# A change to a kernel

A Trainium2 kernel in Tile for eight cores. Each change is traced through the code before it is run; then its result is given, and at the end why.

## The kernel

This version passes the check below.

~~~python
import numpy as np
import ml_dtypes
from concourse import mybir, bass
F = mybir.dt.float32
B = mybir.dt.bfloat16
U32 = mybir.dt.uint32
I32 = mybir.dt.int32
A = mybir.ActivationFunctionType
O = mybir.AluOpType
E = 7
QADD = (1, 1)
ORDER = """
fill:t fill:t fill:t fill:t fill:t fill:t fill:t fill:t fill:t fill:t fill:t fill:t fill:t fill:t fill:t fill:t bn1:v
TxT:t bn0:v sgw:t fill:t fill:t ag1:v exT:s fill:t sg:v misc2:g ag0:v fill:t fill:t vpe:v nmean:v lgt:t misc:g fill:t
fill:t lga1:v Twk:t lga0:v pow:g Twd:t fill:t ewk1:v fill:t ewd:s fill:t fill:t xn0:v fill:t ewk0:s ewq0:g fill:t
xn1:v Txn0:t ewq1:v Txn1:t lgb1:v exn0:s fill:t lgb0:v fill:t fill:t mx1:v fill:t exn1:s mx0:v qp00:t ix1:v ix0:v
lat1:t esb:v qp10:t qe00:v elat1:s bes:t qe10:s lat2:t qp01:t ees:v lat0:t qp11:t sqq00:g elat2:s elat0:v qe01:s kp1:t
nm2:v nm3:v oneh:v kp0:t qe11:s xm2:v L1b:t nm4:v sqq10:g sqq01:s es:v L131:t nm0:v onef0:v onef1:v L120:t qc0:v
sqq11:s L130:t L121:t qs1:g ke10:s nm1:v nrq1:t nm6:v xm0:v ke01:s nrq0:t nm5:v wvo1:t xm6:v sqk10:s xm4:v L100:t
sqk01:v L110:t ke11:s ewvo1:v L140:t ke00:s qc1:g L160:t ks1:v L111:t sqk11:s wvo0:t L151:t kc1:v sqk00:s L150:t
L141:t ewvo0:s kc0:v nrk0:t gelu0:s L161:t ka1:v qs0:g L101:t nrk1:t qa1:v gelu1:s m2010:t m2000:t table:s m2110:t
chk:v ks0:v m2111:t sc110:t sc113:t sc112:t ka0:v chm:t m2112:t qa0:g m2113:t chi:s sc111:t m2011:t ym11:v m2012:t
zero:s m2013:t ex112:s m2100:t ym01:v m2101:t ex111:s m2102:t dm12:v m2103:t ex110:s dm11:v sc003:t sc002:t ex113:s
ym10:v sc001:t dm10:g sc000:t m2001:t ex001:s dm13:v m2002:t m310:t ex003:s dm01:g m311:t ex002:s m2003:t dm03:g
sc102:t ex000:s ym00:v sc101:t sc100:t sc103:t dm02:g av01:t th1:s ex103:s dm00:v av03:t m300:t rec01:v gg1:v ex101:s
rec03:v av00:t nrm01:v ex100:s m301:t nrm03:v av02:t av13:t rec00:v ex102:s rec02:v nrm00:v tra03:t th0:s av10:t
rec13:v nrm02:v eat03:s av12:t gg0:v nrm13:s rec10:v tra00:t rec12:v tra02:t nrm10:v woo03:t tra01:t eat00:v eat02:s
av11:t nrm12:v eat01:s tra10:t rec11:v woo00:t tra12:t nrm11:v eat10:s woo01:t tra13:t eat12:s woo02:t tra11:t eat13:v
woo12:t fina0:v eat11:s woo13:t finb0:v woo10:t woo11:t fina1:v finb1:v
"""
BANK = dict(kv.split("=") for kv in """
warm=7 at00=1 at01=0 at02=7 at03=1 at10=1 at11=4 at12=0 at13=6 av00=6 av01=2 av02=5 av03=3 av10=3 av11=4 av12=6 av13=2
es=3 g=1 good=4 h0=5 h1=3 k00=1 k01=4 k10=2 k11=0 lat=1 lat2=4 norm=6 o0=5 o1=0 q00=0 q01=5 q10=2 q11=6 s000=3 s001=5
s002=2 s003=1 s100=1 s101=5 s102=0 s103=6 s110=6 s111=3 s112=2 s113=0 wd=1 wk=0 wvo0=7 wvo1=2 xT=0 xn=1 y0=7 y00=7
y01=5 y1=4 y10=4 y11=1
""".split())
def input_shard_spec():
    return {"L0_attn_x": (("core_a", "core_b", "hbm"), None, None)}
def _tables():
    inv = 1.0 / 10000.0 ** (np.arange(0, 64, 2, dtype=np.float32) / 64.0)
    fr = (np.arange(256, dtype=np.float32)[:, None] * inv[None, :].astype(np.float32)).T
    cos = np.tile(np.cos(fr), (4, 1))
    sin = np.tile(np.sin(fr), (4, 1))
    return np.concatenate([cos, sin, -sin], axis=1).astype(np.float32)
def kernel(tc, ins, outs):
    nc = tc.nc
    bf = ml_dtypes.bfloat16
    out = outs[0]
    x = ins["L0_attn_x"][0]
    wq, wkd, wku, wvu, wo = (ins["L0_attn_" + n] for n in ("wq", "w_kv_down", "w_k_up", "w_v_up", "wo"))
    gw, gb, w1, b1, w2, b2 = (ins["L0_ffn_" + n] for n in ("gate_w", "gate_b", "w1", "b1", "w2", "b2"))
    trig_d = nc.inline_tensor(_tables().astype(bf), name="trig")
    small = np.zeros((128, 16), np.float32)
    small[:, 0:8] = np.arange(8)[None, :]
    small[0:8, 8] = small[32:40, 8] = np.arange(8)
    small_d = nc.inline_tensor(small, name="small")
    with tc.sbuf_pool(name="sb", bufs=1) as sb, tc.psum_pool(name="pm", bufs=1) as pm, tc.manual_schedule():
        def T(shape, dt, name):
            return sb.tile(shape, dt, name=name)
        R = {}
        def op(name):
            def reg(fn):
                R[name] = fn
                return fn
            return reg
        psum = {}
        def P(name, dt=F):
            if name not in psum:
                psum[name] = pm.tile([128, 512 if dt == F else 1024], dt, name="p_" + name, tag="b" + BANK[name])
            return psum[name]
        def evac(e, dst, src):
            if e == "s":
                nc.scalar.activation(dst, src, A.Copy)
            else:
                nc.vector.tensor_copy(dst, src)
        ones = T([128, 256], B, "ones")
        nc.vector.memset(ones[:], 1.0)
        warm = T([128, 1], F, "warm")
        nc.scalar.activation(warm[:], ones[:, 0:1], A.Gelu)
        ident = T([128, 128], B, "ident")
        nc.gpsimd.affine_select(ident[:], ones[:, 0:128], pattern=[[1, 128]], base=0, channel_multiplier=-1,
                                compare_op=O.is_equal, fill=0.0)
        mhalf = T([128, 2], F, "mhalf")
        nc.gpsimd.memset(mhalf[:], -0.5)
        wvbd = T([128, 8, 128], B, "wvbd")
        nc.vector.memset(wvbd[:], 0.0)
        tri = T([128, 128], B, "tri")
        xt = T([128, 2, 128], B, "xt")
        nc.sync.dma_start(out=xt[:], in_=x.rearrange("(t p) d -> p t d", p=128))
        wku_n = T([128, 4, 2, 64], B, "wku_n")
        nc.scalar.dma_start(out=wku_n[:], in_=wku.rearrange("(i p c) l -> p i c l", i=4, c=2))
        gw_s = T([128, 8], B, "gw_s")
        nc.sync.dma_start(out=gw_s[:], in_=gw[:, :])
        wkd_n = T([64, 128], B, "wkd_n")
        nc.sync.dma_start(out=wkd_n[:], in_=wkd[:, :])
        wq_n = T([128, 1, 1024], B, "wq_n")
        nc.sync.dma_start_transpose(out=wq_n[:], in_=wq[:, :])
        gb_s = T([128, 8], B, "gb_s")
        nc.gpsimd.dma_start(out=gb_s[:], in_=gb.rearrange("(o e) -> o e", o=1).broadcast_to([128, 8]))
        small_s = T([128, 16], F, "small_s")
        nc.gpsimd.dma_start(out=small_s[:], in_=small_d[:, :])
        trig = T([128, 3, 256], B, "trig")
        nc.sync.dma_start(out=trig[:], in_=trig_d[:, :].rearrange("p (a t) -> p a t", a=3))
        woT = T([128, 8, 128], B, "woT")
        w1_s = [T([128, n, 512], B, f"w1_{o}") for o, n in ((0, 2), (2, 3), (5, 2))]
        for w, (o, n) in zip(w1_s, ((0, 2), (2, 3), (5, 2))):
            nc.sync.dma_start(out=w[:], in_=w1[1 + o:1 + o + n].rearrange("e d h -> d e h"))
            if o == 2:
                nc.sync.dma_start_transpose(out=woT[:], in_=wo[:, :])
        b1_s = T([40, 512], B, "b1_s")
        for r in (0, 32):
            nc.gpsimd.dma_start(out=b1_s[r:r + 8, :], in_=b1[:, :])
        wv4 = wvu.rearrange("(c two d) l -> two d c l", two=2, d=64)
        nc.sync.dma_start(out=wvbd[0:64, :, 0:64], in_=wv4[0])
        nc.sync.dma_start(out=wvbd[64:128, :, 64:128], in_=wv4[1])
        b2_s = T([8, 128], B, "b2_s")
        nc.sync.dma_start(out=b2_s[:], in_=b2[:, :])
        w2_s = [T([128, n, 4, 128], B, f"w2_{o}") for o, n in ((0, 4), (4, 3))]
        for w, (o, n) in zip(w2_s, ((0, 4), (4, 3))):
            nc.sync.dma_start(out=w[:], in_=w2[1 + o:1 + o + n].rearrange("e (p c) d -> p e c d", c=4))
        iota8 = small_s[:, 0:8]
        iotap = small_s[0:40, 8:9]
        lat1 = T([128, 2, 65], B, "lat1")
        pw = P("warm")
        @op("fill")
        def _(e):
            nc.tensor.matmul(pw[:, 0:128], lhsT=ones[:, 0:128], rhs=ones[:, 0:128], start=True, stop=True)
        st = T([128, 2, 6], F, "st")
        mv = T([128, 2, 2], F, "mv")
        rstd = T([128, 2], F, "rstd")
        vpe = T([128, 2], F, "vpe")
        nmean = T([128, 2], F, "nmean")
        xT = T([128, 2, 128], B, "xT")
        xn = T([128, 2, 128], B, "xn")
        xnT = T([128, 2, 128], B, "xnT")
        xnT2 = xnT[:].rearrange("p a b -> p (a b)")
        sg = T([128, 8], F, "sg")
        lg0 = T([128, 2, 8], F, "lg0")
        lg = T([128, 2, 8], F, "lg")
        latT = T([128, 2, 128], B, "latT")
        for t in range(2):
            op(f"bn{t}")(lambda e, t=t: nc.vector.bn_stats(st[:, t, :], xt[:, t, :]))
            op(f"ag{t}")(lambda e, t=t: nc.vector.bn_aggr(mv[:, t, :], st[:, t, :]))
            op(f"xn{t}")(lambda e, t=t: nc.vector.tensor_scalar(xn[:, t, :], xt[:, t, :], mv[:, t, 0:1], rstd[:, t:t + 1], op0=O.subtract, op1=O.mult))
            op(f"Txn{t}")(lambda e, t=t: nc.tensor.transpose(P("xn", B)[:, t * 128:(t + 1) * 128], xn[:, t, :], ident[:]))
            op(f"exn{t}")(lambda e, t=t: evac(e, xnT[:, t, :], P("xn", B)[:, t * 128:(t + 1) * 128]))
            op(f"lat{t}")(lambda e, t=t: nc.tensor.matmul(P("lat")[:, t * 128:(t + 1) * 128], lhsT=wdT[:], rhs=xnT[:, t, :], start=True, stop=True))
            op(f"elat{t}")(lambda e, t=t: evac(e, latT[:, t, :], P("lat")[:, t * 128:(t + 1) * 128]))
            op(f"lga{t}")(lambda e, t=t: nc.vector.scalar_tensor_tensor(lg0[:, t, :], sg[:], nmean[:, t:t + 1], P("g")[:, t * 8:t * 8 + 8], op0=O.mult, op1=O.add))
            op(f"lgb{t}")(lambda e, t=t: nc.vector.scalar_tensor_tensor(lg[:, t, :], lg0[:, t, :], rstd[:, t:t + 1], gb_s[:], op0=O.mult, op1=O.add))
        op("vpe")(lambda e: nc.vector.tensor_scalar(vpe[:], mv[:, :, 1], 1e-5, None, op0=O.add))
        op("pow")(lambda e: nc.gpsimd.tensor_tensor(rstd[:], vpe[:], mhalf[:], op=O.pow))
        op("nmean")(lambda e: nc.vector.tensor_scalar(nmean[:], mv[:, :, 0], -1.0, None, op0=O.mult))
        @op("misc")
        def _(e):
            nc.gpsimd.memset(lat1[:], 1.0)
            nc.gpsimd.affine_select(tri[:], ones[:, 0:128], pattern=[[1, 128]], base=0, channel_multiplier=-1,
                                    compare_op=O.is_ge, fill=0.0)
        @op("TxT")
        def _(e):
            for t in range(2):
                nc.tensor.transpose(P("xT", B)[:, t * 128:(t + 1) * 128], xt[:, t, :], ident[:])
        op("exT")(lambda e: evac(e, xT[:].rearrange("p a b -> p (a b)"), P("xT", B)[:, 0:256]))
        op("sgw")(lambda e: nc.tensor.matmul(P("g")[:, 16:24], lhsT=ones[:, 0:128], rhs=gw_s[:], start=True, stop=True))
        @op("lgt")
        def _(e):
            for t in range(2):
                nc.tensor.matmul(P("g")[:, t * 8:t * 8 + 8], lhsT=xT[:, t, :], rhs=gw_s[:], start=True, stop=True)
        op("sg")(lambda e: nc.vector.tensor_copy(sg[:], P("g")[:, 16:24]))
        wkT = [T([128, 2, 4, 32], B, f"wkT{a}") for a in range(2)]
        wqT = [T([128, 4, 128], B, f"wqT{gg}") for gg in range(2)]
        wdT = T([128, 128], B, "wdT")
        op("Twd")(lambda e: nc.tensor.transpose(P("wd", B)[:, 0:64], wkd_n[:], ident[0:64, 0:64]))
        op("ewd")(lambda e: evac(e, wdT[:].rearrange("p (n l) -> p n l", n=2), P("wd", B)[:, 0:64].unsqueeze(1).to_broadcast([128, 2, 64])))
        @op("Twk")
        def _(e):
            for i in range(4):
                for c in range(2):
                    for h in range(2):
                        r = slice(64 * h, 64 * h + 64)
                        nc.tensor.transpose(P("wk", B)[r, (2 * i + c) * 64:(2 * i + c + 1) * 64], wku_n[r, i, c], ident[r, r])
        for a in range(2):
            @op(f"ewk{a}")
            def _(e, a=a):
                for c in range(2):
                    evac(e, wkT[a][:].rearrange("d h i (y c) -> d c h i y", c=2)[:, c], P("wk", B)[:, 0:512].rearrange("d (i c h a y) -> d c a h i y", i=4, c=2, h=2, a=2)[:, c, a])
        def ew(e, gg):
            v = wq_n[:, 0, :].rearrange("d (i g f) -> d g f i", i=4, g=2)[:, gg].rearrange("d (k j) i -> d k i j", j=32)
            evac(e, wqT[gg][:].rearrange("d k (i j) -> d k i j", i=4), v)
        for gg in range(2):
            op(f"ewq{gg}")(lambda e, gg=gg: ew(e, gg))
        @op("lat2")
        def _(e):
            for t in range(2):
                nc.tensor.matmul(P("lat2")[:, t * 64:(t + 1) * 64], lhsT=xnT[:, t, :], rhs=wdT[:, 0:64], start=True, stop=True)
        op("elat2")(lambda e: evac(e, lat1[:, :, 0:64], P("lat2")[:, 0:128].rearrange("p (t l) -> p t l", t=2)))
        mx = T([128, 2, 8], F, "mx")
        ix = T([128, 2, 8], U32, "ix")
        es = T([128, 2], F, "es")
        esb = T([128, 2], B, "esb")
        onef = T([128, 2, 8], F, "onef")
        esbc = T([128, 256], B, "esbc")
        xmT = T([128, E, 256], B, "xmT")
        nmask = T([128, E, 256], B, "nmask")
        onehT = T([40, 2, 128], B, "onehT")
        onehT2 = onehT[:].rearrange("p a b -> p (a b)")
        for t in range(2):
            op(f"mx{t}")(lambda e, t=t: nc.vector.max(mx[:, t, :], lg[:, t, :]))
            op(f"ix{t}")(lambda e, t=t: nc.vector.max_index(ix[:, t, :], mx[:, t, :], lg[:, t, :]))
            op(f"onef{t}")(lambda e, t=t: nc.vector.tensor_scalar(onef[:, t, :], iota8, es[:, t:t + 1], None, op0=O.is_equal))
        op("esb")(lambda e: nc.vector.tensor_tensor(esb[:], ix[:, :, 0], ix[:, :, 1], op=O.max))
        op("es")(lambda e: nc.vector.tensor_copy(es[:], esb[:]))
        @op("bes")
        def _(e):
            for t in range(2):
                nc.tensor.matmul(P("es")[:, t * 128:(t + 1) * 128], lhsT=esb[:, t:t + 1].to_broadcast([128, 128]), rhs=ident[:], start=True, stop=True)
        op("ees")(lambda e: evac(e, esbc[:], P("es")[:, 0:256]))
        op("oneh")(lambda e: nc.vector.tensor_scalar(onehT2, esbc[0:40, :], iotap, None, op0=O.is_equal))
        eng = {"v": nc.vector, "g": nc.gpsimd}
        for x_ in range(E):
            op(f"nm{x_}")(lambda e, x_=x_: nc.vector.tensor_scalar(nmask[:, x_], esbc[:], float(x_ + 1), None, op0=O.is_equal))
        for o_, n_ in ((0, 2), (2, 2), (4, 2), (6, 1)):
            op(f"xm{o_}")(lambda e, o_=o_, n_=n_: eng[e].tensor_tensor(
                xmT[:, o_:o_ + n_, :], nmask[:, o_:o_ + n_, :], xnT2.unsqueeze(1).to_broadcast([128, n_, 256]), op=O.mult))
        qr, kr, qc, qs, kc, ks, kk, qq = ([T([128, 4, 2, 128], B, f"{n}{t}") for t in range(2)]
                                      for n in ("qr", "kr", "qc", "qs", "kc", "ks", "kk", "qq"))
        for n, w, src, r, c, s in (("q", wqT, xnT, qr, qc, qs), ("k", wkT, latT, kr, kc, ks)):
            for t in range(2):
                for gg in range(2):
                    def kproj(e, t=t):
                        for g2 in range(2):
                            for a in range(2):
                                for h in range(2):
                                    nc.tensor.matmul(P(f"k{t}{h}")[:, (g2 * 2 + a) * 128:(g2 * 2 + a + 1) * 128],
                                                     lhsT=wkT[a][64 * h:64 * h + 64, g2].rearrange("d i j -> d (i j)"),
                                                     rhs=latT[64 * h:64 * h + 64, t, :], start=True, stop=True, tile_position=(64 * h, 0))
                    def proj(e, n=n, w=w, src=src, t=t, gg=gg):
                        p = P(f"{n}{t}{gg}")
                        for g2 in range(2):
                            for a in range(2):
                                nc.tensor.matmul(p[:, (g2 * 2 + a) * 128:(g2 * 2 + a + 1) * 128],
                                                 lhsT=w[gg][:, 2 * g2 + a, :], rhs=src[:, t, :], start=True, stop=True)
                    def pev(e, n=n, r=r, t=t, gg=gg):
                        evac(e, r[t][:, 2 * gg:2 * gg + 2].rearrange("p g a t -> p (g a t)"), P(f"{n}{t}{gg}")[:])
                    if n == "q":
                        op(f"qp{t}{gg}")(proj)
                    elif gg == 0:
                        op(f"kp{t}")(kproj)
                    op(f"{n}e{t}{gg}")(pev)
                def rc(e, r=r, c=c, t=t):
                    cosb = trig[:, 0, t * 128:(t + 1) * 128]
                    eng[e].tensor_tensor(c[t][:].rearrange("p g a t -> p (g a) t"), r[t][:].rearrange("p g a t -> p (g a) t"),
                                         cosb.unsqueeze(1).to_broadcast([128, 8, 128]), op=O.mult)
                def rs(e, r=r, s=s, t=t):
                    sinb = trig[:, 1:3, t * 128:(t + 1) * 128]
                    eng[e].tensor_tensor(s[t][:, :, ::-1], r[t][:], sinb.unsqueeze(1).to_broadcast([128, 4, 2, 128]), op=O.mult)
                def ad(e, s=s, c=c, o=kk if n == "k" else qq, t=t):
                    eng[e].tensor_tensor(*(v[t][:].rearrange("p g a t -> p (g a t)") for v in (o, c, s)), op=O.add)
                op(f"{n}c{t}")(rc)
                op(f"{n}s{t}")(rs)
                op(f"{n}a{t}")(ad)
        w1v = [w[:].rearrange("d e (p c) -> d e c p", c=4) for w in w1_s]
        w1e = [w1v[0][:, 0], w1v[0][:, 1], w1v[1][:, 0], w1v[1][:, 1], w1v[1][:, 2], w1v[2][:, 0], w1v[2][:, 1]]
        b1v = b1_s[:].rearrange("e (p c) -> e c p", c=4)
        hT = T([128, 4, 256], B, "hT")
        done1 = [0, 0]
        for hh in range(2):
            def l1b(e):
                for j in range(2):
                    for h in range(2):
                        r = slice(32 * h, 32 * h + 8)
                        nc.tensor.matmul(P(f"h{h}")[:, j * 256:(j + 1) * 256], lhsT=b1v[r, 2 * h + j, :], rhs=onehT2[r],
                                         start=(done1[h] == 0 and j == 0), stop=(done1[h] == E and j == 1), tile_position=(32 * h, 0))
                for h in range(2):
                    done1[h] += 1
            op("L1b")(l1b)
            def l1(e, x_, hh):
                for j, c in enumerate((2 * hh, 2 * hh + 1)):
                    nc.tensor.matmul(P(f"h{hh}")[:, j * 256:(j + 1) * 256], lhsT=w1e[x_][:, c, :],
                                     rhs=xmT[:, x_],
                                     start=(done1[hh] == 0 and j == 0), stop=(done1[hh] == E and j == 1))
                done1[hh] += 1
            for x_ in range(E):
                op(f"L1{x_}{hh}")(lambda e, x_=x_, hh=hh: l1(e, x_, hh))
            op(f"gelu{hh}")(lambda e, hh=hh: nc.scalar.activation(hT[:, 2 * hh:2 * hh + 2, :].rearrange("p c t -> p (c t)"), P(f"h{hh}")[:], A.Gelu))
        op("table")(lambda e: nc.scalar.activation(warm[:], ones[:, 0:1], A.Exp))
        sq = {(n, t): T([128, 4, 2, 128], B, f"sq{n}{t}") for n in "qk" for t in range(2)}
        okn = T([128, 1], F, "okn")
        okj = T([128, 64], B, "okj")
        goodi = T([1, 1], I32, "goodi")
        onesf = T([128, 128], F, "onesf")
        ind4 = T([128, 4], B, "ind4")
        @op("misc2")
        def _(e):
            nc.gpsimd.memset(onesf[:], 1.0)
            nc.gpsimd.affine_select(ind4[:], ones[:, 0:4], pattern=[[-32, 4]], base=0, channel_multiplier=1, compare_op=O.is_ge, fill=0.0)
            nc.gpsimd.affine_select(ind4[:], ind4[:], pattern=[[32, 4]], base=31, channel_multiplier=-1, compare_op=O.is_ge, fill=0.0)
        for k_, (n, t) in enumerate(sq):
            src = (qr if n == "q" else kr)[t]
            for gg in range(2):
                def square(e, o=sq[n, t], src=src, gg=gg):
                    o, i = (v[:, 2 * gg:2 * gg + 2].rearrange("p g a t -> p (g a t)") for v in (o, src))
                    if e == "s":
                        nc.scalar.activation(o, i, A.Square)
                    else:
                        eng[e].tensor_tensor(o, i, i, op=O.mult)
                def norms(e, o=sq[n, t], k_=k_):
                    for g in range(4):
                        for a in range(2):
                            nc.tensor.matmul(P("norm")[:, 16 * k_ + 4 * g:16 * k_ + 4 * g + 4], lhsT=o[:, g, a, :], rhs=ind4[:],
                                             start=(a == 0), stop=(a == 1))
                op(f"sq{n}{t}{gg}")(square)
            op(f"nr{n}{t}")(norms)
        op("chk")(lambda e: nc.vector.scalar_tensor_tensor(okj[:], P("norm")[:, 0:64], 576.0, ones[:, 0:64], op0=O.is_le, op1=O.mult, accum_out=okn[:]))
        op("chm")(lambda e: nc.tensor.matmul(P("good")[0:1, 0:1], lhsT=okn[:], rhs=onesf[:, 0:1], start=True, stop=True))
        op("chi")(lambda e: evac(e, goodi[:], P("good")[0:1, 0:1]))
        @op("zero")
        def _(e):
            v = nc.values_load(goodi[0:1, 0:1], engines=[mybir.EngineType.Activation], min_val=0, max_val=128 * 64)
            begun = [p[:] for k, p in psum.items() if k[0] == "s"]
            with tc.If(v < 128 * 64):
                for k in [k.rearrange("p g a t -> p (g a t)") for k in (kk[0][:], kk[1][:])] + begun:
                    nc.scalar.activation(k, k, A.Copy, scale=0.0)
        PT = {}
        for qb, kb in ((0, 0), (1, 0), (1, 1)):
            for g in range(4):
                def sc(e, qb=qb, kb=kb, g=g):
                    n = 0
                    last = 1 if QADD[qb] else 3
                    for a in range(2):
                        for rhs in (qq[qb][:, g, a],) if QADD[qb] else (qc[qb][:, g, a], qs[qb][:, g, a]):
                            for i in range(4):
                                nc.tensor.matmul(P(f"s{qb}{kb}{i}")[:, g * 128:(g + 1) * 128], lhsT=kk[kb][32 * i:32 * i + 32, g, a, :],
                                                 rhs=rhs[32 * i:32 * i + 32], start=(n == 0), stop=(n == last),
                                                 tile_position=(32 * i, 0))
                            n += 1
                op(f"sc{qb}{kb}{g}")(sc)
            for i in range(4):
                PT[qb, kb, i] = T([128, 4, 128], B, f"e{qb}{kb}{i}")
                op(f"ex{qb}{kb}{i}")(lambda e, qb=qb, kb=kb, i=i: nc.scalar.activation(
                    PT[qb, kb, i][:].rearrange("p g q -> p (g q)"), P(f"s{qb}{kb}{i}")[:], A.Exp, scale=0.125))
                def dm(e, t):
                    if e == "v":
                        nc.vector.tensor_tensor(t[:], t[:], tri[:].unsqueeze(1).to_broadcast([128, 4, 128]), op=O.mult)
                    else:
                        nc.gpsimd.affine_select(t[:], t[:], pattern=[[0, 4], [1, 128]], base=0, channel_multiplier=-1,
                                                compare_op=O.is_ge, fill=0.0)
                if qb == kb:
                    op(f"dm{qb}{i}")(lambda e, t=PT[qb, kb, i]: dm(e, t))
        An = [T([128, 16, 64], B, f"An{t}") for t in range(2)]
        AT = [T([128, 8, 128], B, f"AT{t}") for t in range(2)]
        rl = [T([128, 16], F, f"rl{t}") for t in range(2)]
        wvo = T([128, 8, 128], B, "wvo")
        gg_ = [T([128, 128], F, f"g{t}") for t in range(2)]
        tmp = [T([128, 128], F, f"tmp{t}") for t in range(2)]
        mine = [T([128, 128], B, f"mine{t}") for t in range(2)]
        every = [T([n, 8, 256], B, f"every{k}") for k, n in enumerate((64, 32, 32))]
        for hh in range(2):
            def twvo(e, hh):
                for c in range(4):
                    nc.tensor.matmul(P(f"wvo{hh}")[:, c * 128:(c + 1) * 128], lhsT=wvbd[:, 4 * hh + c, :], rhs=woT[:, 4 * hh + c, :], start=True, stop=True)
            op(f"wvo{hh}")(lambda e, hh=hh: twvo(e, hh))
            op(f"ewvo{hh}")(lambda e, hh=hh: evac(e, wvo[:, 4 * hh:4 * hh + 4].rearrange("p c o -> p (c o)"), P(f"wvo{hh}")[:]))
        done_s = {}
        def av(qb, i, sfx=""):
            p = P(f"av{qb}{i}{sfx}")[:, 0:260].rearrange("p (g l) -> p g l", g=4)
            for g in range(4):
                for kb in range(qb + 1):
                    nc.tensor.matmul(p[:, g, :], lhsT=PT[qb, kb, i][:, g, :], rhs=lat1[:, kb, :], start=(kb == 0), stop=(kb == qb))
        def rec(qb, i, sfx=""):
            p = P(f"av{qb}{i}{sfx}")[:, 0:260].rearrange("p (g l) -> p g l", g=4)
            nc.vector.reciprocal(rl[qb][:, 4 * i:4 * i + 4], p[:, :, 64])
        def nrm(qb, i, e, sfx=""):
            p = P(f"av{qb}{i}{sfx}")[:, 0:260].rearrange("p (g l) -> p g l", g=4)
            if e == "v":
                nc.vector.tensor_tensor(An[qb][:, 4 * i:4 * i + 4, :], p[:, :, 0:64],
                                        rl[qb][:, 4 * i:4 * i + 4].unsqueeze(2).to_broadcast([128, 4, 64]), op=O.mult)
            else:
                for g in range(4):
                    nc.scalar.activation(An[qb][:, 4 * i + g, :], p[:, g, 0:64], A.Copy, scale=rl[qb][:, 4 * i + g:4 * i + g + 1])
        def tra(qb, i, sfx=""):
            for c in (2 * i, 2 * i + 1):
                nc.tensor.transpose(P(f"at{qb}{i}{sfx}", B)[:, (c % 2) * 128:(c % 2 + 1) * 128], An[qb][:, 2 * c:2 * c + 2, :].rearrange("p h l -> p (h l)"), ident[:])
        def eat(qb, i, e, sfx=""):
            evac(e, AT[qb][:, 2 * i:2 * i + 2].rearrange("p c t -> p (c t)"), P(f"at{qb}{i}{sfx}", B)[:, 0:256])
        def woo(qb, i, sfx=""):
            k = f"o{qb}{sfx}"
            n = done_s.get(k, 0)
            for j, c in enumerate((2 * i, 2 * i + 1)):
                nc.tensor.matmul(P(k)[:, 0:128], lhsT=AT[qb][:, c, :], rhs=wvo[:, c, :], start=(n == 0 and j == 0), stop=(n == 3 and j == 1))
            done_s[k] = n + 1
        def fina(t, sfx=""):
            nc.vector.tensor_tensor(tmp[t][:], P(f"o{t}{sfx}")[:, 0:128], gg_[t][:], op=O.mult)
        for qb in range(2):
            for i in range(4):
                op(f"av{qb}{i}")(lambda e, qb=qb, i=i: av(qb, i))
                op(f"rec{qb}{i}")(lambda e, qb=qb, i=i: rec(qb, i))
                op(f"nrm{qb}{i}")(lambda e, qb=qb, i=i: nrm(qb, i, e))
                op(f"tra{qb}{i}")(lambda e, qb=qb, i=i: tra(qb, i))
                op(f"eat{qb}{i}")(lambda e, qb=qb, i=i: eat(qb, i, e))
                op(f"woo{qb}{i}")(lambda e, qb=qb, i=i: woo(qb, i))
            op(f"fina{qb}")(lambda e, qb=qb: fina(qb))
            op(f"finb{qb}")(lambda e, qb=qb: eng[e].tensor_tensor(mine[qb][:], tmp[qb][:], xt[:, qb, :], op=O.add))
        ym = [T([128, E, 128], B, f"ym{t}") for t in range(2)]
        th = [T([128, 128], F, f"th{t}") for t in range(2)]
        for t in range(2):
            for hh, (o, n) in enumerate(((0, 4), (4, 3))):
                def m2(e, t=t, hh=hh, c=0, n=n):
                    nc.tensor.matmul(P(f"y{t}{hh}")[:, 0:n * 128].rearrange("p (e o) -> p e o", e=n), lhsT=hT[:, c, t * 128:(t + 1) * 128],
                                     rhs=w2_s[hh][:, :, c, :], start=(c == 0), stop=(c == 3))
                for c in range(4):
                    op(f"m2{t}{hh}{c}")(lambda e, f=m2, c=c: f(e, c=c))
                op(f"ym{t}{hh}")(lambda e, t=t, hh=hh, o=o, n=n: nc.vector.tensor_tensor(
                    ym[t][:, o:o + n, :], P(f"y{t}{hh}")[:, 0:n * 128].rearrange("p (e o) -> p e o", e=n),
                    onef[:, t, 1 + o:1 + o + n].unsqueeze(2).to_broadcast([128, n, 128]), op=O.mult))
            def m3(e, t, hh):
                if hh == 0:
                    nc.tensor.matmul(P(f"y{t}")[:, 0:128], lhsT=onehT[0:8, t, :], rhs=b2_s[:], start=True, stop=False)
                for x_ in (range(4), range(4, E))[hh]:
                    nc.tensor.matmul(P(f"y{t}")[:, 0:128], lhsT=ident[:], rhs=ym[t][:, x_, :], start=False, stop=(x_ == E - 1))
            for hh in range(2):
                op(f"m3{t}{hh}")(lambda e, t=t, hh=hh: m3(e, t, hh))
            op(f"th{t}")(lambda e, t=t: nc.scalar.activation(th[t][:], P(f"y{t}")[:, 0:128], A.Tanh))
            op(f"gg{t}")(lambda e, t=t: nc.vector.scalar_tensor_tensor(gg_[t][:], th[t][:], 1.0, P(f"y{t}")[:, 0:128], op0=O.add, op1=O.mult))
        def with_max(t):
            n = 128 * (t + 1)
            for h in range(16):
                i, g = h // 4, h % 4
                r = slice(32 * i, 32 * i + 32)
                ps = pm.tile([128, 512], F, name=f"fs{t}{h}", tag=f"b{h % 2}")
                for kb in range(t + 1):
                    terms = [(q[t][r, g, a, :], kk[kb][r, g, a, :])
                             for a in range(2) for q in ((qq,) if QADD[t] else (qc, qs))]
                    for j, (q, k) in enumerate(terms):
                        nc.tensor.matmul(ps[:, kb * 128:kb * 128 + 128], lhsT=q, rhs=k, start=(j == 0), stop=(j == len(terms) - 1),
                                         tile_position=(32 * i, 0))
                sc = T([128, 256], F, f"fsc{t}{h % 2}") if h < 2 else sc2[h % 2]
                m = T([128, 2], F, f"fm{t}{h % 2}") if h < 2 else m2_[h % 2]
                pe = T([128, 256], B, f"fp{t}{h % 2}") if h < 2 else pe2[h % 2]
                if h == 0:
                    sc2, m2_, pe2 = [sc], [m], [pe]
                elif h == 1:
                    sc2.append(sc), m2_.append(m), pe2.append(pe)
                nc.vector.tensor_copy(sc[:, 0:n], ps[:, 0:n])
                nc.gpsimd.affine_select(sc[:, n - 128:n], sc[:, n - 128:n], pattern=[[-1, 128]], base=0, channel_multiplier=1,
                                        compare_op=O.is_ge, fill=-3e38)
                nc.vector.tensor_reduce(m[:, 0:1], sc[:, 0:n], axis=mybir.AxisListType.X, op=O.max)
                nc.vector.tensor_scalar(m[:, 1:2], m[:, 0:1], -0.125, None, op0=O.mult)
                nc.scalar.activation(pe[:, 0:n], sc[:, 0:n], A.Exp, bias=m[:, 1:2], scale=0.125)
                pt = pm.tile([128, 1024], B, name=f"ft{t}{h}", tag=f"b{2 + h % 2}")
                for kb in range(t + 1):
                    nc.tensor.transpose(pt[:, kb * 128:kb * 128 + 128], pe[:, kb * 128:kb * 128 + 128], ident[:])
                for kb in range(t + 1):
                    nc.vector.tensor_copy(PT[t, kb, i][:, g, :], pt[:, kb * 128:kb * 128 + 128])
            for i in range(4):
                BANK[f"av{t}{i}f"], BANK[f"at{t}{i}f"], BANK[f"o{t}f"] = "4", "5", "6"
                av(t, i, "f"), rec(t, i, "f"), nrm(t, i, "v", "f"), tra(t, i, "f"), eat(t, i, "v", "f"), woo(t, i, "f")
            fina(t, "f")
            nc.gpsimd.tensor_tensor(mine[t][:], tmp[t][:], xt[:, t, :], op=O.add)
        def guard():
            v = nc.values_load(goodi[0:1, 0:1], engines=[mybir.EngineType.PE, mybir.EngineType.Activation, mybir.EngineType.DVE,
                                                         mybir.EngineType.Pool], min_val=0, max_val=128 * 64)
            with tc.If(v < 128 * 64):
                for t in range(2):
                    R[f"ka{t}"]("v")
                with_max(0)
                with_max(1)
        for o in ORDER.split():
            name, e = o.split(":")
            R[name](e)
        with tc.collective(replica_groups=[list(range(8))], shared_outs=[e[:] for e in every], sems=3) as cc:
            pieces = ((0, 0, 64), (1, 0, 32), (1, 32, 64))
            guard()
            for n, (t, a, b) in enumerate(pieces):
                cc.remote_dma_broadcast_einops(every[n][:], mine[t][2 * a:2 * b, :], remote_sem=cc.sems[n],
                                               repeat="R (q two) f -> S q R (two f)", sizes={"two": 2})
            for n, (t, a, b) in enumerate(pieces):
                cc.wait_inc(cc.sems[n], 16, acquire=[every[n][:]])
                (nc.scalar if n == 1 else nc.sync).dma_start(
                    out=out[:, t * 128 + 2 * a:t * 128 + 2 * b, :].rearrange("b (q two) d -> q b (two d)", two=2), in_=every[n][:])
~~~

## The check

Each version is built for the chip and then run in the instruction-level simulator with its race detector on. The run must end, and the outputs must be finite and agree with the reference within bounds. A version can fail by a data race, a semaphore race, a deadlock, NaN or inf, wrong values, a read of memory that it has not written, or a refusal by the build. The simulator fills memory that was never written with NaN and refuses most reads of bytes that still belong to an earlier tile. Tile gives a tile its slot at its first write; tiles of one tag take their slots in the order in which the code first writes them, while other ready work may be reordered; a deadlock over slots is found when the kernel is built.

## Change 1, to the kernel above

~~~diff
--- before.py
+++ after.py
@@ -11,21 +11,21 @@
 QADD = (1, 1)
 ORDER = """
 fill:t fill:t fill:t fill:t fill:t fill:t fill:t fill:t fill:t fill:t fill:t fill:t fill:t fill:t fill:t fill:t bn1:v
-TxT:t bn0:v sgw:t fill:t fill:t ag1:v exT:s fill:t sg:v misc2:g ag0:v fill:t fill:t vpe:v nmean:v lgt:t misc:g fill:t
-fill:t lga1:v Twk:t lga0:v pow:g Twd:t fill:t ewk1:v fill:t ewd:s fill:t fill:t xn0:v fill:t ewk0:s ewq0:g fill:t
-xn1:v Txn0:t ewq1:v Txn1:t lgb1:v exn0:s fill:t lgb0:v fill:t fill:t mx1:v fill:t exn1:s mx0:v qp00:t ix1:v ix0:v
-lat1:t esb:v qp10:t qe00:v elat1:s bes:t qe10:s lat2:t qp01:t ees:v lat0:t qp11:t sqq00:g elat2:s elat0:v qe01:s kp1:t
-nm2:v nm3:v oneh:v kp0:t qe11:s xm2:v L1b:t nm4:v sqq10:g sqq01:s es:v L131:t nm0:v onef0:v onef1:v L120:t qc0:v
-sqq11:s L130:t L121:t qs1:g ke10:s nm1:v nrq1:t nm6:v xm0:v ke01:s nrq0:t nm5:v wvo1:t xm6:v sqk10:s xm4:v L100:t
-sqk01:v L110:t ke11:s ewvo1:v L140:t ke00:s qc1:g L160:t ks1:v L111:t sqk11:s wvo0:t L151:t kc1:v sqk00:s L150:t
-L141:t ewvo0:s kc0:v nrk0:t gelu0:s L161:t ka1:v qs0:g L101:t nrk1:t qa1:v gelu1:s m2010:t m2000:t table:s m2110:t
-chk:v ks0:v m2111:t sc110:t sc113:t sc112:t ka0:v chm:t m2112:t qa0:g m2113:t chi:s sc111:t m2011:t ym11:v m2012:t
-zero:s m2013:t ex112:s m2100:t ym01:v m2101:t ex111:s m2102:t dm12:v m2103:t ex110:s dm11:v sc003:t sc002:t ex113:s
-ym10:v sc001:t dm10:g sc000:t m2001:t ex001:s dm13:v m2002:t m310:t ex003:s dm01:g m311:t ex002:s m2003:t dm03:g
-sc102:t ex000:s ym00:v sc101:t sc100:t sc103:t dm02:g av01:t th1:s ex103:s dm00:v av03:t m300:t rec01:v gg1:v ex101:s
-rec03:v av00:t nrm01:v ex100:s m301:t nrm03:v av02:t av13:t rec00:v ex102:s rec02:v nrm00:v tra03:t th0:s av10:t
-rec13:v nrm02:v eat03:s av12:t gg0:v nrm13:s rec10:v tra00:t rec12:v tra02:t nrm10:v woo03:t tra01:t eat00:v eat02:s
-av11:t nrm12:v eat01:s tra10:t rec11:v woo00:t tra12:t nrm11:v eat10:s woo01:t tra13:t eat12:s woo02:t tra11:t eat13:v
+TxT:t bn0:v sgw:t fill:t fill:t ag1:v exT:s fill:t sg:v misc2:g ag0:v fill:t fill:t nmean:v lgt:t misc:g fill:t fill:t
+lga1:v Twk:t lga0:v pow:g Twd:t fill:t ewk1:v fill:t ewd:s fill:t fill:t xn0:v fill:t ewk0:s ewq0:g fill:t xn1:v
+Txn0:t ewq1:v Txn1:t lgb1:v exn0:s fill:t lgb0:v fill:t fill:t mx1:v fill:t exn1:s mx0:v qp00:t ix1:v ix0:v lat1:t
+esb:v qp10:t qe00:v elat1:s bes:t qe10:s lat2:t qp01:t ees:v lat0:t qp11:t sqq00:g elat2:s elat0:v qe01:s kp1:t nm2:v
+nm3:v oneh:v kp0:t qe11:s xm2:v L1b:t nm4:v sqq10:g sqq01:s es:v L131:t nm0:v onef0:v onef1:v L120:t qc0:v sqq11:s
+L130:t L121:t qs1:g ke10:s nm1:v nrq1:t nm6:v xm0:v ke01:s nrq0:t nm5:v wvo1:t xm6:v sqk10:s xm4:v L100:t sqk01:v
+L110:t ke11:s ewvo1:v L140:t ke00:s qc1:g L160:t ks1:v L111:t sqk11:s wvo0:t L151:t kc1:v sqk00:s L150:t L141:t
+ewvo0:s kc0:v nrk0:t gelu0:s L161:t ka1:v qs0:g L101:t nrk1:t qa1:v gelu1:s m2010:t m2000:t table:s m2110:t chk:v
+ks0:v m2111:t sc110:t sc113:t sc112:t ka0:v chm:t m2112:t qa0:g m2113:t chi:s sc111:t m2011:t ym11:v m2012:t zero:s
+m2013:t ex112:s m2100:t ym01:v m2101:t ex111:s m2102:t dm12:v m2103:t ex110:s dm11:v sc003:t sc002:t ex113:s ym10:v
+sc001:t dm10:g sc000:t m2001:t ex001:s dm13:v m2002:t m310:t ex003:s dm01:g m311:t ex002:s m2003:t dm03:g sc102:t
+ex000:s ym00:v sc101:t sc100:t sc103:t dm02:g av01:t th1:s ex103:s dm00:v av03:t m300:t rec01:v gg1:v ex101:s rec03:v
+av00:t nrm01:v ex100:s m301:t nrm03:v av02:t av13:t rec00:v ex102:s rec02:v nrm00:v tra03:t th0:s av10:t rec13:v
+nrm02:v eat03:s av12:t gg0:v nrm13:s rec10:v tra00:t rec12:v tra02:t nrm10:v woo03:t tra01:t eat00:v eat02:s av11:t
+nrm12:v eat01:s tra10:t rec11:v woo00:t tra12:t nrm11:v eat10:s woo01:t tra13:t eat12:s woo02:t tra11:t eat13:v
 woo12:t fina0:v eat11:s woo13:t finb0:v woo10:t woo11:t fina1:v finb1:v
 """
 BANK = dict(kv.split("=") for kv in """
@@ -86,7 +86,8 @@
         nc.vector.memset(wvbd[:], 0.0)
         tri = T([128, 128], B, "tri")
         xt = T([128, 2, 128], B, "xt")
-        nc.sync.dma_start(out=xt[:], in_=x.rearrange("(t p) d -> p t d", p=128))
+        for t in range(2):
+            nc.sync.dma_start(out=xt[:, t], in_=x[t * 128:(t + 1) * 128, :])
         wku_n = T([128, 4, 2, 64], B, "wku_n")
         nc.scalar.dma_start(out=wku_n[:], in_=wku.rearrange("(i p c) l -> p i c l", i=4, c=2))
         gw_s = T([128, 8], B, "gw_s")
@@ -96,20 +97,20 @@
         wq_n = T([128, 1, 1024], B, "wq_n")
         nc.sync.dma_start_transpose(out=wq_n[:], in_=wq[:, :])
         gb_s = T([128, 8], B, "gb_s")
-        nc.gpsimd.dma_start(out=gb_s[:], in_=gb.rearrange("(o e) -> o e", o=1).broadcast_to([128, 8]))
+        nc.sync.dma_start(out=gb_s[:], in_=gb.rearrange("(o e) -> o e", o=1).broadcast_to([128, 8]))
         small_s = T([128, 16], F, "small_s")
-        nc.gpsimd.dma_start(out=small_s[:], in_=small_d[:, :])
+        nc.sync.dma_start(out=small_s[:], in_=small_d[:, :])
         trig = T([128, 3, 256], B, "trig")
         nc.sync.dma_start(out=trig[:], in_=trig_d[:, :].rearrange("p (a t) -> p a t", a=3))
+        b1_s = T([40, 512], B, "b1_s")
+        for r in (0, 32):
+            nc.sync.dma_start(out=b1_s[r:r + 8, :], in_=b1[:, :])
         woT = T([128, 8, 128], B, "woT")
         w1_s = [T([128, n, 512], B, f"w1_{o}") for o, n in ((0, 2), (2, 3), (5, 2))]
         for w, (o, n) in zip(w1_s, ((0, 2), (2, 3), (5, 2))):
             nc.sync.dma_start(out=w[:], in_=w1[1 + o:1 + o + n].rearrange("e d h -> d e h"))
             if o == 2:
                 nc.sync.dma_start_transpose(out=woT[:], in_=wo[:, :])
-        b1_s = T([40, 512], B, "b1_s")
-        for r in (0, 32):
-            nc.gpsimd.dma_start(out=b1_s[r:r + 8, :], in_=b1[:, :])
         wv4 = wvu.rearrange("(c two d) l -> two d c l", two=2, d=64)
         nc.sync.dma_start(out=wvbd[0:64, :, 0:64], in_=wv4[0])
         nc.sync.dma_start(out=wvbd[64:128, :, 64:128], in_=wv4[1])
@@ -128,7 +129,6 @@
         st = T([128, 2, 6], F, "st")
         mv = T([128, 2, 2], F, "mv")
         rstd = T([128, 2], F, "rstd")
-        vpe = T([128, 2], F, "vpe")
         nmean = T([128, 2], F, "nmean")
         xT = T([128, 2, 128], B, "xT")
         xn = T([128, 2, 128], B, "xn")
@@ -148,8 +148,7 @@
             op(f"elat{t}")(lambda e, t=t: evac(e, latT[:, t, :], P("lat")[:, t * 128:(t + 1) * 128]))
             op(f"lga{t}")(lambda e, t=t: nc.vector.scalar_tensor_tensor(lg0[:, t, :], sg[:], nmean[:, t:t + 1], P("g")[:, t * 8:t * 8 + 8], op0=O.mult, op1=O.add))
             op(f"lgb{t}")(lambda e, t=t: nc.vector.scalar_tensor_tensor(lg[:, t, :], lg0[:, t, :], rstd[:, t:t + 1], gb_s[:], op0=O.mult, op1=O.add))
-        op("vpe")(lambda e: nc.vector.tensor_scalar(vpe[:], mv[:, :, 1], 1e-5, None, op0=O.add))
-        op("pow")(lambda e: nc.gpsimd.tensor_tensor(rstd[:], vpe[:], mhalf[:], op=O.pow))
+        op("pow")(lambda e: nc.gpsimd.scalar_tensor_tensor(rstd[:], mv[:, :, 1], 1e-5, mhalf[:], op0=O.add, op1=O.pow))
         op("nmean")(lambda e: nc.vector.tensor_scalar(nmean[:], mv[:, :, 0], -1.0, None, op0=O.mult))
         @op("misc")
         def _(e):
~~~

### Trace

1. The diff, hunk by hunk.
 - `ORDER`: `vpe:v` disappears between `fill:t` and `nmean:v`; the rest is re-wrapped text. It touches the VectorE queue.
 - `xt` load: one DMA through `rearrange("(t p) d -> p t d")` becomes two, `xt[:, t]` from `x[t * 128:(t + 1) * 128, :]`, both on sync.
 - `gb_s` and `small_s`: the issuing queue goes from gpsimd to sync.
 - `b1_s`: tile and loads move up, before `woT` and `w1_s`, and go from gpsimd to sync.
 - Tile `vpe` `[128, 2]` F is removed from pool `sb`.
 - `op("vpe")` is removed, and `pow` becomes `nc.gpsimd.scalar_tensor_tensor(rstd[:], mv[:, :, 1], 1e-5, mhalf[:], op0=O.add, op1=O.pow)`.
 - No PSUM bank, collective semaphore or `BANK` entry is altered.

2. `ORDER`. The question is whether the re-wrap lost or swapped a token. The old second line ends `vpe:v nmean:v lgt:t misc:g fill:t` and the third starts `fill:t lga1:v`. The new text reads `nmean:v lgt:t misc:g fill:t fill:t` and then `lga1:v Twk:t lga0:v pow:g`.
 - Middle: the old `chk:v ks0:v m2111:t sc110:t sc113:t sc112:t ka0:v chm:t` appears in the same order across two new lines.
 - End: the old `av11:t nrm12:v eat01:s ... tra11:t eat13:v` appears again, and `woo12:t fina0:v ... finb1:v` is unchanged context.
 - The loop `R[name](e)` looks up each name. `vpe` is in neither `R` nor `ORDER`, so there is no KeyError. All other registered names keep their tokens.

3. Other readers of `vpe`. The old code names `vpe` in the tile line, in `op("vpe")` and in `op("pow")`. The first two are removed, and the third now reads `mv`. `with_max` and `guard` do not name it. No dangling name is left.

4. `xt`, by hand. `x = ins["L0_attn_x"][0]` was split by `(t p)` with p=128 into a tile with t=2, so x is [256, 128].
 - t=0: `xt[:, 0]` is [128, 128], from x rows 0..127.
 - t=1: `xt[:, 1]`, from rows 128..255.
 - The old form put row t*128+p at `xt[p, t]`; the new form does the same. Both sides have 128 on the outermost dim and 256-byte rows. The two destinations are disjoint halves of each partition's 512 bytes, so unordered completion between them harms nothing.

5. Readers of `xt`. `bn1` reads `xt[:, 1, :]`, `bn0` reads `xt[:, 0, :]`, `TxT` reads both, and `xn{t}`, `finb{t}` and the guarded `with_max(t)` read one half each. Could `TxT`, issued early on PE, start with one half missing? Tile tracks read-after-write from the access patterns and puts in the waits, and each half is an ordinary tile region with its own writer. `tc.manual_schedule()` fixes order on the engines; the code contains no hand-written semaphore for these loads. The reads are covered by the dependencies that Tile records.

6. `gb_s` on sync. The source is `gb` viewed as [1, 8] and broadcast to [128, 8], with a step-0 source dim. The Trainium skill's DMA page permits a source that repeats; only a repeated destination element is bad. The destination is 128 partitions of 16 bytes. Does it cast? That same page allows casting on gpsimd only. `gb_s` is bf16, and the dtype of `gb` is not printed at the input. The sibling inputs `x`, `gw`, `w1` and `b2` already go by sync into bf16 tiles, so those are bf16 in DRAM. A float32 `gate_b` beside a bf16 `gate_w` is unlikely, but no printed line states its dtype. This remains a small residue.

7. `small_s` on sync. `small` is `np.float32` and `small_s` is F, so there is no cast. Its readers are `iota8` in `onef{t}` and `iotap` in `oneh`, both much later on VectorE.

8. `b1_s` on sync, two trips: r=0 writes partitions 0..7 and r=32 writes 32..39, each [8, 512] bf16 from `b1`. Partitions 8..31 are unwritten; `l1b` reads `slice(32 * h, 32 * h + 8)`, which is exactly the written rows. The name `b1_s` is defined before `b1v`. The cast question is as in step 6: `b2` is loaded by sync into bf16, and `b1` is its twin.

9. Sync queue neighbours. No moved load waits on compute: `gb_s`, `small_s` and `b1_s` have no earlier writer. The two `dma_start_transpose` calls stay on sync in the same order, and no other queue transposes, so the crossbar hazard between streams does not arise. The later `wvbd` loads wait on a VectorE memset that is issued before everything and waits on nothing. No cycle is formed.

10. The new `pow`, operands. `mv` is [128, 2, 2] F, so `mv[:, :, 1]` is [128, 2] with step 2 elements, in SBUF. `mhalf` is [128, 2] F, all -0.5 from the gpsimd memset. The output `rstd` is [128, 2] F. The shapes agree, and every operand starts on partition 0. No operand is in PSUM, which GpSimd could not touch.

11. `pow`, value. `scalar_tensor_tensor` computes (in0 op0 scalar) op1 in1; `lga` uses it as sg·nmean + P("g"), in the same argument order. Here it gives (var + 1e-5) ** -0.5, the old result. No rounding changes beyond fp32, since `vpe` was an F tile.

12. `pow`, ordering. `mv[:, t, :]` is written by `ag1` and `ag0` on VectorE, both before `pow:g` in `ORDER`. Across engines Tile adds the wait. `mhalf` was memset on the same queue. Consecutive Pool instructions are no barrier between Q7 cores, but each core reads only its own 16 partitions of `mhalf`, and Tile tracks that pair too. `rstd` is then read by `xn0`, `xn1` and `lgb{t}`, after `pow` in the list. No instruction but `pow` read `vpe`: `nmean` reads `mv` directly.

13. `pow`, legality. Does GpSimd take `scalar_tensor_tensor`, and with `O.pow`? The old line proves `O.pow` on GpSimd for `tensor_tensor`, and the two-input elementwise form on that engine. The Trainium skill does not list which engines take `scalar_tensor_tensor`, nor which second operators; the kernel's other uses are all on `nc.vector`. The question stays open in the printed lines, and it is a place where the build could object.

14. Space. The tile `vpe` leaves the pool and nothing is added, so SBUF shrinks.

15. Weighing. Order, values and written bytes all hold. The riskiest new access is GpSimd reading `mv[:, :, 1]` in the fused `pow`; `ag1`/`ag0` before `pow:g`, with the dependency Tile tracks, close its ordering. What is left is a build refusal, over the engine of that instruction or, less likely, over a cast on a moved load. A pass is the forecast, with refusal as the main alternative.

Verdict before the run: it passes the check (chance of passing: 71 in 100).

### Result

The version was refused by the build.

~~~text
ValueError: I-295: Engine Pool is invalid for TensorScalarPtr instruction. Must be DVE. A scalar_tensor_tensor runs only on the Vector engine (DVE), and the compiler refuses the program. Use nc.vector.scalar_tensor_tensor
~~~

## Trying a fix

Step 13 found this fault: I-295 refuses Engine Pool for the `nc.gpsimd.scalar_tensor_tensor` in `op("pow")`. The repair needs a legal add and power without `vpe`; two Pool `tensor_tensor` calls supply both in forms the passing kernel already used, `O.add` and `O.pow`.

~~~diff
--- before.py
+++ after.py
@@ -83,4 +83,6 @@
         mhalf = T([128, 2], F, "mhalf")
         nc.gpsimd.memset(mhalf[:], -0.5)
+        eps = T([128, 2], F, "eps")
+        nc.gpsimd.memset(eps[:], 1e-5)
         wvbd = T([128, 8, 128], B, "wvbd")
         nc.vector.memset(wvbd[:], 0.0)
@@ -149,5 +151,8 @@
             op(f"lga{t}")(lambda e, t=t: nc.vector.scalar_tensor_tensor(lg0[:, t, :], sg[:], nmean[:, t:t + 1], P("g")[:, t * 8:t * 8 + 8], op0=O.mult, op1=O.add))
             op(f"lgb{t}")(lambda e, t=t: nc.vector.scalar_tensor_tensor(lg[:, t, :], lg0[:, t, :], rstd[:, t:t + 1], gb_s[:], op0=O.mult, op1=O.add))
-        op("pow")(lambda e: nc.gpsimd.scalar_tensor_tensor(rstd[:], mv[:, :, 1], 1e-5, mhalf[:], op0=O.add, op1=O.pow))
+        @op("pow")
+        def _(e):
+            nc.gpsimd.tensor_tensor(rstd[:], mv[:, :, 1], eps[:], op=O.add)
+            nc.gpsimd.tensor_tensor(rstd[:], rstd[:], mhalf[:], op=O.pow)
         op("nmean")(lambda e: nc.vector.tensor_scalar(nmean[:], mv[:, :, 0], -1.0, None, op0=O.mult))
         @op("misc")
~~~

No `scalar_tensor_tensor` is left on Pool. `rstd` holds the variance plus 1e-5, then its power -0.5; Tile orders the pair, and each Q7 core stays on its own partitions. `eps` takes 8 bytes per partition, as `vpe` did. The remaining risk is a fault the refusal hid, such as a cast in a moved load of `gb` or `b1`. That is unlikely, so a pass is expected. Chance of passing: 90 in 100.

The patched version passed the check.

The section above says that step 13 found this fault; the step only asked whether GpSimd takes the instruction and left that open, and it was the build that found the fault. The pass confirms that the refusal lay in the one `pow` instruction and that two Pool `tensor_tensor` calls replace it; the patched version was not run on a chip. The patch cures the fault for the check. It gives up the fusion into a single instruction and needs the tile `eps`, while VectorE stays free of the epsilon add.

## Why change 1 failed

The deciding rule is that a `scalar_tensor_tensor` runs only on the Vector engine. It comes from the build's message and concerns the instruction's type, so operand values, order and the moved loads play no part. Before the change the epsilon add was a `tensor_scalar` on VectorE and only a `tensor_tensor` ran on GpSimd; the calls in `lga{t}`, `lgb{t}`, `chk` and `gg{t}` are all on `nc.vector`.

On a chip. The build refuses this version, so no program exists and nothing reaches a chip.

The trace in hindsight. Step 13 reached the right line and left it open. It inferred from `tensor_tensor` with `O.pow` on GpSimd that the engine takes the power and a two-input form, which says nothing of another instruction type with a scalar and a second operator. Printed hints were there: `square`, `rc`, `rs`, `ad` and `xm` choose the engine through `eng[e]` and all use `tensor_tensor`, while every `scalar_tensor_tensor` is fixed to `nc.vector`; and the passing code spent a separate `vpe` instruction before the GpSimd `pow`. These suggest the restriction without proving it; someone who knows the rule needs only the one line.

Step 15 called the read of `mv[:, :, 1]` the riskiest new access and closed its ordering. It did name a refusal over the engine of that instruction as what was left, but weighed that open risk too low and forecast a pass. The second refusal named, a cast on a moved load, does not occur: the patched version keeps the `gb_s` and `b1_s` loads on sync and passes.

To carry over. When a change fuses two instructions and keeps the engine of one of them, check that the fused instruction type itself is allowed on that engine: `scalar_tensor_tensor` is refused on GpSimd even where `tensor_tensor` with the same operator is accepted.
